# A change to a kernel

A Trainium2 kernel in raw Bass. Each change is traced through the code before it is run; then its result is given, and at the end why.

## The inputs

The reference program's inputs, by name, type and shape:

~~~text
L0_attn_hidden_states: float32 [1, 1024, 512]
L0_attn_up_w: float32 [128, 512]
L0_attn_gate_w: float32 [128, 512]
L0_attn_local_point: float32 [128]
L0_attn_local_approx_output: float32 [512, 128]
L0_attn_fuse_weight: float32 [512, 128, 6]
L0_attn_discount_factor: float32 [6]
L0_attn_ffn_gate_w: float32 [1248, 512]
L0_attn_ffn_up_w: float32 [1248, 512]
L0_attn_ffn_down_w: float32 [512, 1248]
L0_ffn_w1: float32 [1792, 512]
L0_ffn_w1_scale: float32 [14, 4]
L0_ffn_w3: float32 [1792, 512]
L0_ffn_w3_scale: float32 [14, 4]
L0_ffn_w2: float32 [512, 1792]
L0_ffn_w2_scale: float32 [4, 14]
L1_attn_Wq: float32 [512, 512]
L1_attn_bq: float32 [512]
L1_attn_Wk: float32 [512, 512]
L1_attn_bk: float32 [512]
L1_attn_Wv: float32 [512, 512]
L1_attn_bv: float32 [512]
L1_attn_Wo: float32 [512, 512]
L1_attn_bo: float32 [512]
L1_ffn_W: float32 [512, 512]
L1_ffn_b: float32 [512]
L1_ffn_Wq: float32 [256, 512]
L1_ffn_Wk: float32 [256, 512]
L1_ffn_A: float32 [8, 16, 512]
L1_ffn_Bm: float32 [8, 512, 16]
L2_ffn_weight: float32 [512, 512]
L2_ffn_bias: float32 [512]
L2_ffn_gate_w: float32 [8, 512]
L2_ffn_in_channel_scale: float32 [8, 512]
L2_ffn_out_channel_scale: float32 [8, 512]
L3_attn_Wq: float32 [4096, 512]
L3_attn_Wk: float32 [1024, 512]
L3_attn_Wv: float32 [1024, 512]
L3_attn_Wo: float32 [512, 4096]
L3_ffn_gate: float32 [8, 16]
L3_ffn_kernel: float32 [512, 512]
L3_ffn_bias: float32 [512]
L3_ffn_lora_A: float32 [16, 32, 512]
L3_ffn_lora_B: float32 [16, 512, 32]
L3_ffn_lora_A_shared: float32 [32, 512]
L3_ffn_lora_B_shared: float32 [512, 32]
~~~

## The kernel

This version passes the check below. Parts that the changes do not touch are left out, as marked.

~~~python
import numpy as np
import concourse.bass as bass
from concourse import mybir
F32 = mybir.dt.float32
F32R = mybir.dt.float32r
ALU = mybir.AluOpType
ACT = mybir.ActivationFunctionType
AX = mybir.AxisListType.X
P = 128
T = 1024
D = 512
TT = T // P
KT = D // P
HT = TT // 2
HALF = T // 2
CHUNK = 3 * D
PA = 2 * D
# ... lines 18 to 54 left out
        for half in halves:
# ... lines 56 to 84 left out
    for c, after in zip(calls, calls[1:] + [None]):
# ... lines 86 to 88 left out
class Chain:
    def __init__(self, eng, sem):
        self.eng, self.sem, self.value = eng, sem, 0
# ... lines 92 to 96 left out
    def link(self, ins):
        self.sig(ins)
        self.wait()
# ... lines 100 to 106 left out
def build(nc, inp, x_in, out, layers=ORDER):
# ... lines 108 to 110 left out
    def sem(name):
        if name not in sems:
            sems[name] = nc.alloc_semaphore(name)
        return sems[name]
# ... lines 115 to 188 left out
    spec = a("spec", [P, 4, HALF])
    sq = a("sq", [P, 4, HALF])
    power_hi = a("power_hi", [P, 2, HALF], F32R)
    power_lo = a("power_lo", [P, 2, HALF], F32R)
    power_sum = a("power_sum", [P, 2, HALF])
    nyq_hi = a("nyq_hi", [P, HALF], F32R)
    nyq_lo = a("nyq_lo", [P, HALF], F32R)
# ... lines 196 to 201 left out
    cross = a("cross", [P, 4, HALF])
    mix = a("mix", [P, 4, HALF])
    mix_hi = a("mix_hi", [P, 4, HALF], F32R)
    mix_lo = a("mix_lo", [P, 4, HALF], F32R)
# ... lines 206 to 269 left out
    Y = nc.alloc_psum_tensor("Y", [P, 4, D], F32)
    W = nc.alloc_psum_tensor("W", [P, 4, D], F32)
    def mm3(o, a_hi, a_lo, b_hi, b_lo, start, stop):
        nc.tensor.matmul(o, a_hi, b_hi, start=start, stop=False)
        nc.tensor.matmul(o, a_lo, b_hi, start=False, stop=False)
        return nc.tensor.matmul(o, a_hi, b_lo, start=False, stop=stop)
# ... lines 276 to 307 left out
        def sem(self, name):
            return sem(f"{self.m.tag}_{name}")
# ... lines 310 to 319 left out
        def row(self, u, q, lo=0, hi=None):
# ... lines 321 to 330 left out
    with nc.Block() as block:
# ... lines 332 to 394 left out
        def _(pool):
            nc.gpsimd.memset(minus_half[:, :], -0.5).then_inc(sem("pool_const"), 1)
            def split_lo(c, slot, sign=False, w_hi=w_hi, w_lo=w_lo, to=None):
                to = slot if to is None else to
                for part, lo, hi in (("a", 0, PA), ("b", PA, CHUNK)):
# ... lines 400 to 403 left out
                    else:
                        nc.gpsimd.tensor_tensor(w_lo[to][:, lo:hi], raw[:, slot, lo:hi], w_hi[to][:, lo:hi].bitcast(F32),
                                                ALU.subtract).then_inc(sem(f"w_lo_{part}"), 1)
# ... lines 407 to 438 left out
            def attention(c):
# ... lines 440 to 449 left out
                def phase(g, qt):
                    ph = Phase(c, g, qt)
                    def pad(u):
# ... lines 453 to 455 left out
                        for v, src in zip(m.v_pad[u % 2], (m.v_hi, m.v_lo)):
                            nc.gpsimd.tensor_tensor(v[:, :, old:old + HD1], m.zero[:, :, :], m.zero[:, :, :], ALU.add)
                            ins = nc.gpsimd.tensor_copy(v[:, 0:ph.nkb, new:new + HD1], src[:, 0:ph.nkb, new:new + HD1].bitcast(F32))
                        ins.then_inc(ph.sem("pad"), 1)
                    def normalise(u, q):
# ... lines 461 to 463 left out
                        nc.gpsimd.tensor_tensor(v, v, m.rinv[:, ph.sum_at(row)].broadcast_to((P, n)), ALU.mult)\
                            .then_inc(ph.sem("norm_pool"), 1)
                    def lo(i):
                        split_lo(ph.chunk + i, (c.cb + i) % 2, w_hi=m.w_hi, w_lo=m.w_lo, to=ph.w_slot(i))
                    if qt == 0:
                        lo(1)
                    if c.kind == ATT3:
                        for t in range(HT):
                            pool.wait_ge(ph.sem("by_sin"), ph.tiles + (t + 1))
                            rot = m.rot[t % 2][:, :, :].rearrange("p h d -> p (h d)")
                            nc.gpsimd.tensor_tensor(rot, rot, m.by_sin[:, :, :].rearrange("p h d -> p (h d)"), ALU.add)\
# ... lines 475 to 505 left out
        def _(act):
            n_scaled = [0]
            def split_hi(c, part, loop=None):
# ... lines 509 to 520 left out
                lo, hi = (0, PA) if part == "a" else (PA, CHUNK)
                nc.scalar.activation(w_hi[slot][:, lo:hi], raw[:, slot, lo:hi], ACT.Sign if sign else ACT.Copy)\
                    .then_inc(sem(f"w_hi_{part}"), 1)
            def turn(n, half):
                for t in range(HT):
                    act.wait_ge(sem("turned"), n * HT + t + 1)
                    nc.scalar.activation(xt_hi[:, :, tok(half, t):tok(half, t) + P],
                                         W[:, t % 2, :].rearrange("p (k q) -> p k q", k=KT), ACT.Copy).then_inc(sem("xt_hi"), 1)
            def gate0_terms(c, ms):
                for m in ms:
                    act.wait_ge(*((sem("term"), ORDERS * c.n + m) if m else (sem("up_copied"), c.n + 1)))
                    kw = {} if m == 0 else dict(scale=coef[:, m - 1:m])
                    nc.scalar.activation(term_hi[m][:, :], term[:, m, :], ACT.Copy if m == 0 else ACT.Identity, **kw)\
                        .then_inc(sem("term_hi"), 1)
            def gated_call(c):
                steps, cb, _ = gated(c)
                if c.kind == GATE0:
                    split_hi(cb, "a")
                    act.wait_ge(sem("w_free_a"), cb)
                    nc.scalar.activation(term[:, 0, :], W[:, 0, :], ACT.Copy).then_inc(sem("up_copied"), 1)
                    gate0_terms(c, [0])
                    split_hi(cb, "b")
                def step(i, j=None):
# ... lines 544 to 546 left out
                    act.wait_ge(sem("w_free_a"), off * 2 + (cb + i + 1))
                    nc.scalar.activation(s_buf[:, p, :], W[:, 2 * p, :], ACT.Silu).then_inc(sem("silu"), 1)
                    act.wait_ge(sem("h"), off * 2 + (c.sb + i + 1))
                    nc.scalar.activation(h_hi[p][:, :], h_buf[:, p, :], ACT.Copy).then_inc(sem("h_hi"), 1)
# ... lines 551 to 569 left out
            def ffn1_call(c):
                cb = c.cb
                split(cb + 1)
                split(cb + 2)
                act.wait_ge(sem("w_free_a"), cb + 2)
                nc.scalar.activation(q_sb[:, :, :], W[:, :, 0:EXP1 * DK1], ACT.Copy).then_inc(sem("q_copied"), 1)
                nc.scalar.activation(h1[:, :, :], Y[:, 0, :].rearrange("p (e r) -> p e r", r=RANK1), ACT.Copy)\
                    .then_inc(sem("h1_copied"), 1)
                split(cb + 3)
                act.wait_ge(sem("score1"), c.n + 1)
                nc.scalar.activation(soft1[:, :, :], score1[:, :, :], ACT.Exp, scale=DK1 ** -0.5).then_inc(sem("exp1"), 1)
                act.wait_ge(sem("wh_turned"), c.n + 1)
                nc.scalar.activation(wht_hi[:, :], W[:, 0, :], ACT.Copy).then_inc(sem("wht_hi"), 1)
                split(cb + 4)
            def ffn2_call(c):
                if c.first:
                    act.wait_ge(sem("aux"), c.aux)
                    nc.scalar.activation(small2_hi[:, :], small2[:, :], ACT.Copy)
                    nc.scalar.activation(chan_hi[0:E2, :], chan[0:E2, :], ACT.Copy).then_inc(sem("chan_hi"), 1)
                split(c.cb + 1)
                act.wait_ge(sem("logit"), c.n + 1)
                nc.scalar.activation(route[:, :, :], logit[:, :, :], ACT.Exp).then_inc(sem("exp2"), 1)
                act.wait_ge(sem("route_turned"), c.n + 1)
                nc.scalar.activation(rt_hi[0:E2, :], W[0:E2, 1, :], ACT.Copy).then_inc(sem("rt_hi"), 1)
                turn(c.ts[1], c.half)
                act.wait_ge(sem("out_scale"), c.n + 1)
                nc.scalar.activation(out_sc[:, :, :], W[:, :, :], ACT.Copy).then_inc(sem("out_sc"), 1)
                split(c.cb + 2)
            def att2_call(c):
                cb = c.cb
# ... lines 600 to 610 stand in the diff
                    nc.scalar.activation(corr[:, t, 0:D], W[:, t, :], ACT.Copy).then_inc(sem("corr"), 1)
                for t in range(HT):
                    act.wait_ge(sem("nmax2"), c.n * HT + t + 1)
# ... lines 614 to 621 stand in the diff
                    split(c.cb + 1)
                    act.wait_ge(sem("gmat"), c.n // 2 + 1)
                    nc.scalar.activation(gmat_hi[:, :], gmat[:, :, :].rearrange("p b r -> p (b r)"), ACT.Copy).then_inc(sem("gmat_hi"), 1)
                    split(c.cb + 2)
                    act.wait_ge(sem("eff"), c.n + 1)
                    nc.scalar.activation(aeff_hi[:, :, :], W[:, :, 0:B3 * R3], ACT.Copy).then_inc(sem("eff_hi"), 1)
                    split(c.cb + 3)
                    act.wait_ge(sem("eff"), c.n + 2)
                    nc.scalar.activation(beff_hi[:, :, :], Y[:, 0:2, :], ACT.Copy).then_inc(sem("eff_hi"), 1)
                split(c.mb + 1)
                act.wait_ge(sem("h3"), c.n + 1)
                nc.scalar.activation(h3_hi[:, :], h3[:, :], ACT.Copy)
                nc.scalar.activation(hs_hi[:, :], W[0:R3, 1, :], ACT.Copy).then_inc(sem("h3_hi"), 1)
                split(c.mb + 2)
            def attention(c):
                m = att[c.kind]
                def phase(g, qt):
                    ph = Phase(c, g, qt)
                    def hi(i):
                        slot = (c.cb + i) % 2
                        for part in "ab":
                            act.wait_ge(sem(f"raw{slot}"), g * (16 * m.ch // 2) + 16 * ((c.cb + i) // 2 + 1))
                            act.wait_ge(sem(f"w_free_{part}"), ph.chunk + (i + 1 - m.ch))
                            lo, hi_ = (0, PA) if part == "a" else (PA, CHUNK)
                            nc.scalar.activation(m.w_hi[ph.w_slot(i)][:, lo:hi_], raw[:, slot, lo:hi_], ACT.Copy)\
                                .then_inc(sem(f"w_hi_{part}"), 1)
                    def project1(t):
                        s, tt = t % 2, qt * HT + t
                        act.wait_ge(ph.sem("qkv"), ph.tiles + (t + 1))
                        for i, dst in ((0, m.q_parts[s][:, :, :, 0, :]), (1, m.k_parts[s][:, :, 0, :, :])):
                            src = m.qkv[:, s, i, :, :].rearrange("p h (one d) -> p h one d", one=1)
                            nc.scalar.activation(dst, src.broadcast_to((P, m.heads, 2, HD1)), ACT.Copy)
                        nc.scalar.activation(m.v_hi[:, tt, :], m.qkv[:, s, 2, :, :].rearrange("p h d -> p (h d)"), ACT.Copy)\
                            .then_inc(ph.sem("parts_hi"), 1)
                    def turned1(t):
                        act.wait_ge(ph.sem("qk_turned"), ph.tiles + (t + 1))
                        nc.scalar.activation(m.q[:, :, t * P:(t + 1) * P], Y[:, 0, :].rearrange("p (h q) -> p h q", q=P), ACT.Copy,
                                             scale=HD1 ** -0.5).then_inc(ph.sem("q_out"), 1)
                    def project3(t):
                        s, tt = t % 2, qt * HT + t
                        act.wait_ge(ph.sem("by_sin"), ph.tiles + (t + 1))
                        nc.scalar.activation(m.v_hi[:, tt, :], W[:, 2 * s + 1, P:2 * P], ACT.Copy).then_inc(ph.sem("v_hi"), 1)
                    def turned3(t):
                        tt = qt * HT + t
                        act.wait_ge(ph.sem("qk_turned"), ph.tiles + (t + 1))
                        nc.scalar.activation(m.q_hi[:, :, t * P:(t + 1) * P], Y[:, 0, :].rearrange("p (h q) -> p h q", q=P), ACT.Copy)
                        nc.scalar.activation(m.k_hi[:, tt * P:(tt + 1) * P], Y[:, 1, 0:P], ACT.Copy, scale=HD3 ** -0.5)\
# ... lines 669 to 677 left out
                    def upper(u, j):
# ... lines 679 to 681 left out
                        nc.scalar.activation(m.pt_hi[s][:, ph.cols(j):HALF], Y[:, s, ph.cols(j):HALF], ACT.Copy).then_inc(ph.sem("pt_hi"), 1)
                    def out(u):
# ... lines 684 to 686 left out
                        nc.scalar.activation(m.o_raw, Y[:, AV, :], ACT.Copy).then_inc(ph.sem("o_out"), 1)
                    def out_hi(u):
                        act.wait_ge(ph.sem("o_out"), ph.units + (u + 1))
                        nc.scalar.activation(m.o_hi[:, u, :], m.o_raw, ACT.Copy).then_inc(ph.sem("o_hi"), 1)
# ... lines 691 to 717 left out
                    else:
                        act.wait_ge(ph.sem("out"), ph.no + 1)
                        nc.scalar.activation(m.o_hi[:, 0, :], m.out[:, :], ACT.Copy).then_inc(ph.sem("o_hi"), 1)
# ... lines 721 to 732 left out
            nc.scalar.activation(ident_r[:, :], ident[:, :], ACT.Copy)
            nc.scalar.activation(mask_r[:, :], mask[:, :], ACT.Copy).then_inc(sem("const_r"), 1)
# ... lines 735 to 743 left out
        def _(dve):
            chain = Chain(dve, sem("dve"))
            xc = [0]
            def measure(half):
                for t in range(HT):
                    ins = nc.vector.bn_stats(stats[:, t, :], x[:, half * HT + t, :])
                chain.link(ins)
                for t in range(HT):
                    ins = nc.vector.bn_aggr(mv[:, t, :], stats[:, t, :])
                chain.link(ins)
                nc.vector.tensor_scalar(var_eps[:, :], mv[:, :, 1], EPS, None, ALU.add).then_inc(sem("var_ready"), 1)
            def turn_in(ln, half):
                dve.wait_ge(sem("rstd"), ln + 1)
                for t in range(HT):
                    nc.vector.tensor_scalar(xn[:, t, :], x[:, half * HT + t, :], mv[:, t, 0:1], rstd[:, t:t + 1],
                                            ALU.subtract, ALU.mult).then_inc(sem("turn_in"), 1)
            def turn(n, half):
                for t in range(HT):
                    dve.wait_ge(sem("xt_hi"), n * HT + t + 1)
                    sl = slice(tok(half, t), tok(half, t) + P)
                    nc.vector.tensor_tensor(xt_lo[:, :, sl], W[:, t % 2, :].rearrange("p (k q) -> p k q", k=KT),
                                            xt_hi[:, :, sl].bitcast(F32), ALU.subtract).then_inc(sem("xt_lo"), 1)
# ... lines 766 to 774 left out
            def scale(n, j=None, of=0):
# ... lines 776 to 780 left out
                nc.vector.tensor_tensor(v, v, sc.broadcast_to((P, 3 * KT, P)), ALU.mult).then_inc(sem("scaled"), 1)
            def residual(half, coef_, name, count):
                dve.wait_ge(sem(name), count)
                for t in range(HT):
                    nc.vector.scalar_tensor_tensor(x[:, half * HT + t, :], Y[:, t, :], coef_, x[:, half * HT + t, :],
                                                   ALU.mult, ALU.add).then_inc(sem("x_ready"), 1)
                    xc[0] += 1
            def term_lo_of(c, ms):
                for m in ms:
                    dve.wait_ge(sem("term_hi"), (ORDERS + 1) * c.n + m + 1)
                    if m == 0:
                        ins = nc.vector.tensor_tensor(term_lo[0][:, :], term[:, 0, :], term_hi[0][:, :].bitcast(F32), ALU.subtract)
                    else:
                        ins = nc.vector.scalar_tensor_tensor(term_lo[m][:, :], term[:, m, :], coef[:, m - 1:m],
                                                             term_hi[m][:, :].bitcast(F32), ALU.mult, ALU.subtract)
                    ins.then_inc(sem("term_lo"), 1)
            def gated_call(c):
                steps, cb, after = gated(c)
                def step(i, j=None):
# ... lines 800 to 802 left out
                    nc.vector.tensor_tensor(h_buf[:, p, :], W[:, 2 * p + 1, :], s_buf[:, p, :], ALU.mult).then_inc(sem("h"), 1)
                    dve.wait_ge(sem("h_hi"), off * 2 + (c.sb + i + 1))
                    nc.vector.tensor_tensor(h_lo[p][:, :], h_buf[:, p, :], h_hi[p][:, :].bitcast(F32), ALU.subtract)\
                        .then_inc(sem("h_lo"), 1)
                def power(m):
                    ins = nc.vector.tensor_tensor(term[:, m, :], term[:, m - 1, :], delta[:, :], ALU.mult)
                    if m == 5:
                        chain.link(ins)
                        ins = nc.vector.tensor_tensor(term[:, m, :], term[:, m, :], near[:, :], ALU.mult)
                    ins.then_inc(sem("term"), 1)
                    dve.wait_ge(sem("term"), ORDERS * c.n + m)
                if c.kind == GATE0:
# ... lines 815 to 817 left out
                    dve.wait_ge(sem("w_free_a"), cb)
                    chain.link(nc.vector.tensor_scalar(delta[:, :], W[:, 1, :], lpoint[:, 0:1], None, ALU.subtract))
                    dve.wait_ge(sem("up_copied"), c.n + 1)
                    chain.link(nc.vector.tensor_scalar(near[:, :], delta[:, :], -THD, None, ALU.is_ge))
                    nc.vector.scalar_tensor_tensor(near[:, :], delta[:, :], THD, near[:, :], ALU.is_le, ALU.mult)\
# ... lines 823 to 826 left out
                    for m in (1, 2):
                        power(m)
                    term_lo_of(c, (1, 2))
                    step(1)
                    for m in (3, 4, 5, 6):
                        power(m)
# ... lines 833 to 851 left out
                residual(c.half, 0.5 if c.kind == FFN0 else 1.0, "w_free_b", cb + steps + after)
            def add_bias(c, bias):
# ... lines 854 to 857 left out
                chain.link(nc.vector.scalar_tensor_tensor(xs, b, 0.5, xs, ALU.mult, ALU.add))
            def over(ap, n):
                return ap.rearrange("p (m one) -> p m one", one=1).broadcast_to((ap.shape[0], ap.shape[1], n))
            def ffn1_call(c):
                add_bias(c, bias1)
                dve.wait_ge(sem("q_copied"), c.n + 1)
                chain.link(nc.vector.tensor_tensor(prod[:, :, :].rearrange("p (t e) d -> p t (e d)", t=HT), W[:, :, EXP1 * DK1:D],
                                                   q_sb[:, :, :], ALU.mult))
                s2 = score1[:, :, :].rearrange("p t e -> p (t e)")
                chain.link(nc.vector.tensor_reduce(s2, prod[:, :, :], AX, ALU.add))
                chain.link(nc.vector.tensor_reduce(top1[:, :], score1[:, :, :], AX, ALU.max))
                nc.vector.tensor_tensor(score1[:, :, :], score1[:, :, :], over(top1[:, :], EXP1), ALU.subtract).then_inc(sem("score1"), 1)
                dve.wait_ge(sem("exp1"), c.n + 1)
                chain.link(nc.vector.tensor_reduce(top1[:, :], soft1[:, :, :], AX, ALU.add))
                chain.link(nc.vector.reciprocal(top1[:, :], top1[:, :]))
                chain.link(nc.vector.tensor_tensor(soft1[:, :, :], soft1[:, :, :], over(top1[:, :], EXP1), ALU.mult))
                dve.wait_ge(sem("h1_copied"), c.n + 1)
                nc.vector.tensor_tensor(wh[:, :, :], h1[:, :, :], over(soft1[:, :, :].rearrange("p t e -> p (t e)"), RANK1), ALU.mult)\
                    .then_inc(sem("wh"), 1)
                dve.wait_ge(sem("wht_hi"), c.n + 1)
                nc.vector.tensor_tensor(wht_lo[:, :], W[:, 0, :], wht_hi[:, :].bitcast(F32), ALU.subtract).then_inc(sem("wht_lo"), 1)
                prepare(c)
                residual(c.half, 0.5, "w_free_a", c.cb + 4)
            def ffn2_call(c):
                add_bias(c, bias2)
                if c.first:
                    dve.wait_ge(sem("chan_hi"), c.n // 2 + 1)
                    nc.vector.tensor_tensor(small2_lo[:, :], small2[:, :], small2_hi[:, :].bitcast(F32), ALU.subtract)
                    nc.vector.tensor_tensor(chan_lo[0:E2, :], chan[0:E2, :], chan_hi[0:E2, :].bitcast(F32), ALU.subtract)\
                        .then_inc(sem("chan_lo"), 1)
                dve.wait_ge(sem("logits"), c.n + 1)
                lg = W[:, 0, 0:HT * E2].rearrange("p (t e) -> p t e", e=E2)
                chain.link(nc.vector.tensor_reduce(top2[:, :], lg, AX, ALU.max))
                nc.vector.tensor_tensor(logit[:, :, :], lg, over(top2[:, :], E2), ALU.subtract).then_inc(sem("logit"), 1)
                dve.wait_ge(sem("exp2"), c.n + 1)
                chain.link(nc.vector.tensor_reduce(top2[:, :], route[:, :, :], AX, ALU.add))
                chain.link(nc.vector.reciprocal(top2[:, :], top2[:, :]))
                nc.vector.tensor_tensor(route[:, :, :], route[:, :, :], over(top2[:, :], E2), ALU.mult).then_inc(sem("route"), 1)
                dve.wait_ge(sem("rt_hi"), c.n + 1)
                nc.vector.tensor_tensor(rt_lo[0:E2, :], W[0:E2, 1, :], rt_hi[0:E2, :].bitcast(F32), ALU.subtract).then_inc(sem("rt_lo"), 1)
                for t in range(HT):
                    dve.wait_ge(sem("in_scale"), c.n * HT + t + 1)
                    nc.vector.tensor_tensor(xn[:, t, :], W[:, t, :], xn[:, t, :], ALU.mult).then_inc(sem("turn_in"), 1)
                turn(c.ts[1], c.half)
                prepare(c)
                dve.wait_ge(sem("out_sc"), c.n + 1)
                dve.wait_ge(sem("w_free_a"), c.cb + 2)
                for t in range(HT):
                    ins = nc.vector.tensor_tensor(scaled_y[:, t, :], Y[:, t, :], out_sc[:, t, :], ALU.mult)
                chain.link(ins)
                for t in range(HT):
                    xs = x[:, c.half * HT + t, :]
                    nc.vector.scalar_tensor_tensor(xs, scaled_y[:, t, :], 0.5, xs, ALU.mult, ALU.add).then_inc(sem("x_ready"), 1)
                    xc[0] += 1
# ... lines 912 to 924 stand in the diff
                    nc.vector.tensor_scalar(nmax2[:, t:t + 1], top8[:, t, 0:1], -1.0, None, ALU.mult).then_inc(sem("nmax2"), 1)
                    chain.link(nc.vector.memset(top8[:, t, TOPK:8], NONE))
                    chain.sig(nc.vector.match_replace(marked[:, t, 0:D + 2], top8[:, t, :], corr[:, t, 0:D + 2], BIG))
                chain.wait()
                for t in range(HT):
                    dve.wait_ge(sem("ex2"), c.n * HT + t + 1)
                    ins = nc.vector.scalar_tensor_tensor(ex2[:, t, :], marked[:, t, 0:D], BIG, ex2[:, t, :], ALU.is_equal, ALU.mult,
                                                         accum_out=sum2[:, t:t + 1])
                    chain.sig(ins)
                chain.wait()
                chain.link(nc.vector.reciprocal(sum2[:, :], sum2[:, :]))
                for t in range(HT):
# ... lines 937 to 951 stand in the diff
                add_bias(c, bias3)
                if c.first:
                    g = over(gate_rep[:, :], R3)
                    r = same_rank[:, :].rearrange("p (one r) -> p one r", one=1).broadcast_to((P, 4 * B3, R3))
                    nc.vector.tensor_tensor(gmat[:, :, :], g, r, ALU.mult).then_inc(sem("gmat"), 1)
                    dve.wait_ge(sem("gmat_hi"), c.n // 2 + 1)
                    nc.vector.tensor_tensor(gmat_lo[:, :], gmat[:, :, :].rearrange("p b r -> p (b r)"), gmat_hi[:, :].bitcast(F32),
                                            ALU.subtract).then_inc(sem("gmat_lo"), 1)
                    dve.wait_ge(sem("eff_hi"), c.n + 1)
                    nc.vector.tensor_tensor(aeff_lo[:, :, :], W[:, :, 0:B3 * R3], aeff_hi[:, :, :].bitcast(F32), ALU.subtract)\
                        .then_inc(sem("eff_lo"), 1)
                    dve.wait_ge(sem("eff_hi"), c.n + 2)
                    nc.vector.tensor_tensor(beff_lo[:, :, :], Y[:, 0:2, :], beff_hi[:, :, :].bitcast(F32), ALU.subtract)\
                        .then_inc(sem("eff_lo"), 1)
                dve.wait_ge(sem("down3"), c.n + 1)
                nc.vector.tensor_tensor(h3[:, :], W[:, 0, :], own_block[:, :], ALU.mult).then_inc(sem("h3"), 1)
                dve.wait_ge(sem("h3_hi"), c.n + 1)
                nc.vector.tensor_tensor(h3_lo[:, :], h3[:, :], h3_hi[:, :].bitcast(F32), ALU.subtract)
                nc.vector.tensor_tensor(hs_lo[:, :], W[0:R3, 1, :], hs_hi[:, :].bitcast(F32), ALU.subtract).then_inc(sem("h3_lo"), 1)
                prepare(c)
                residual(c.half, 0.5, "w_free_b", c.mb + 2)
            def attention(c):
                m = att[c.kind]
                if c.kind == ATT1:
                    dve.wait_ge(sem("aux"), c.aux)
                    b = m.bias_o[:, :].rearrange("p (one d) -> p one d", one=1).broadcast_to((P, TT, D))
                    dve.wait_ge(sem("turn_in"), (c.ts[1] + 1) * HT)
                    chain.link(nc.vector.tensor_tensor(x[:, :, :], x[:, :, :], b, ALU.add))
                else:
                    dve.wait_ge(sem("aux"), c.aux)
                def phase(g, qt):
# ... lines 983 to 985 left out
                    def project1(t):
# ... lines 987 to 991 left out
                        nc.vector.tensor_tensor(qkv, W[:, 2 * s, 0:n], b, ALU.add).then_inc(ph.sem("qkv"), 1)
                        dve.wait_ge(ph.sem("parts_hi"), ph.tiles + (t + 1))
                        for i, hi, dst in ((0, m.q_parts[s][:, :, :, 0, :], m.q_parts[s][:, :, :, 1, :]),
                                           (1, m.k_parts[s][:, :, 0, :, :], m.k_parts[s][:, :, 1, :, :])):
                            src = m.qkv[:, s, i, :, :].rearrange("p h (one d) -> p h one d", one=1)
                            nc.vector.tensor_tensor(dst, src.broadcast_to((P, m.heads, 2, HD1)), hi.bitcast(F32), ALU.subtract)
                        nc.vector.tensor_tensor(m.v_lo[:, tt, :], m.qkv[:, s, 2, :, :].rearrange("p h d -> p (h d)"),
                                                m.v_hi[:, tt, :].bitcast(F32), ALU.subtract).then_inc(ph.sem("v_lo"), 1)
                    def turned1(t):
                        tt = qt * HT + t
                        dve.wait_ge(ph.sem("qk_turned"), ph.tiles + (t + 1))
                        nc.vector.tensor_copy(m.k[:, :, tt * P:(tt + 1) * P], Y[:, 1, :].rearrange("p (h q) -> p h q", q=P))\
                            .then_inc(ph.sem("k_out"), 1)
                    def project3(t):
# ... lines 1006 to 1015 left out
                        nc.vector.tensor_tensor(m.rot[s][:, :, :].rearrange("p h (two d) -> p (h two) d", two=2), qk.rearrange("p (h d) -> p h d", d=HD3 // 2),
                                                cos.broadcast_to((P, 2 * H, HD3 // 2)), ALU.mult)
                        nc.vector.scalar_tensor_tensor(out2[:, :, 0, :], pair[:, :, 1, :], -1.0, sin, ALU.mult, ALU.mult)
                        nc.vector.tensor_tensor(out2[:, :, 1, :], pair[:, :, 0, :], sin, ALU.mult).then_inc(ph.sem("by_sin"), 1)
                        dve.wait_ge(ph.sem("v_hi"), ph.tiles + (t + 1))
                        nc.vector.tensor_tensor(m.v_lo[:, tt, :], W[:, 2 * s + 1, P:2 * P], m.v_hi[:, tt, :].bitcast(F32), ALU.subtract)\
                            .then_inc(ph.sem("v_lo"), 1)
                    def turned3(t):
# ... lines 1024 to 1026 left out
                        nc.vector.tensor_tensor(m.q_lo[:, :, q], Y[:, 0, :].rearrange("p (h q) -> p h q", q=P),
                                                m.q_hi[:, :, q].bitcast(F32), ALU.subtract)
                        nc.vector.scalar_tensor_tensor(m.k_lo[:, kk], Y[:, 1, 0:P], HD3 ** -0.5, m.k_hi[:, kk].bitcast(F32),
                                                       ALU.mult, ALU.subtract).then_inc(ph.sem("k_out"), 1)
# ... lines 1031 to 1035 left out
                    def inverse(row):
# ... lines 1037 to 1039 left out
                        if qt == 0 or row < HT:
                            dve.wait_ge(ph.sem("rinv"), ph.rows + (row + 1))
                            v = ph.row(row // HT, row % HT)
                            nc.vector.tensor_scalar(v, v, inv, None, ALU.mult).then_inc(ph.sem("norm_dve"), 1)
                    def lower(u, j):
# ... lines 1045 to 1048 left out
                        nc.vector.tensor_tensor(m.pt_lo[s][:, q], Y[:, s, q], m.pt_hi[s][:, q].bitcast(F32), ALU.subtract)\
                            .then_inc(ph.sem("pt_lo"), 1)
                    def out_lo(u):
# ... lines 1052 to 1054 left out
                        nc.vector.tensor_tensor(m.o_lo[:, i, :], src, m.o_hi[:, i, :].bitcast(F32), ALU.subtract)\
# ... lines 1056 to 1086 left out
                    if c.kind == ATT1:
                        dve.wait_ge(ph.sem("av"), ph.units + m.heads)
                        nc.vector.tensor_tensor(m.out[:, :], Y[:, AV, :], m.out[:, :], ALU.mult).then_inc(ph.sem("out"), 1)
                        dve.wait_ge(ph.sem("out"), ph.no + 1)
                    out_lo(m.heads - 1)
                    for t in range(HT):
                        dve.wait_ge(ph.sem("wo"), ph.no * HT + (t + 1))
                        xs = x[:, qt * HT + t, :]
                        nc.vector.tensor_tensor(xs, Y[:, 2 + t % 2, :], xs, ALU.add).then_inc(sem("x_ready"), 1)
# ... lines 1096 to 1122 left out
        def _(pe):
# ... lines 1124 to 1132 left out
            def xt(half, k, lo=0, hi=HALF):
                return (xt_hi[:, k, half * HALF + lo:half * HALF + hi], xt_lo[:, k, half * HALF + lo:half * HALF + hi])
# ... lines 1135 to 1137 left out
            def gated_call(c):
                steps, cb, after = gated(c)
                def up(i, j=None):
# ... lines 1141 to 1147 left out
                    for g in range(2):
                        for k in range(KT):
                            w = slice((g * KT + k) * P, (g * KT + k + 1) * P)
                            ins = mm3(W[:, 2 * p + g, :], w_hi[s][:, w], w_lo[s][:, w], *xt(c.half, k), k == 0, k == KT - 1)
                    ins.then_inc(sem("w_free_a"), 1)
                def down(i, j=None):
# ... lines 1154 to 1157 left out
                    last = i == steps - 1 and not after and j is None
                    for t in range(HT):
                        q = slice(t * P, (t + 1) * P)
                        ins = mm3(Y[:, t, :], h_hi[p][:, q], h_lo[p][:, q], w_hi[s][:, PA:CHUNK], w_lo[s][:, PA:CHUNK],
                                  i == 0 and c.kind == FFN0, last)
                    ins.then_inc(sem("w_free_b"), 1)
                def terms(chunk, lo, m, start, stop, signal):
                    s = chunk % 2
                    pe.wait_ge(sem("term_lo"), (ORDERS + 1) * c.n + m + 1)
                    for t in range(HT):
                        q = slice(t * P, (t + 1) * P)
                        ins = mm3(Y[:, t, :], term_hi[m][:, q], term_lo[m][:, q], w_hi[s][:, lo:lo + D], w_lo[s][:, lo:lo + D],
# ... lines 1170 to 1172 left out
                if c.kind == GATE0:
                    s = (cb - 1) % 2
                    pe.wait_ge(sem("w_lo_a"), cb)
                    for g in range(2):
                        for k in range(KT):
                            w = slice((g * KT + k) * P, (g * KT + k + 1) * P)
                            ins = mm3(W[:, g, :], w_hi[s][:, w], w_lo[s][:, w], *xt(c.half, k), k == 0, k == KT - 1)
                    ins.then_inc(sem("w_free_a"), 1)
                up(0)
                y_free(c)
                if c.kind == GATE0:
                    pe.wait_ge(sem("w_lo_b"), cb)
                    terms(cb - 1, PA, 0, True, False, "w_free_b")
# ... lines 1186 to 1192 left out
                if c.kind == GATE0:
                    for q in range(2):
# ... lines 1195 to 1197 left out
                        terms(chunk, D, 3 * q + 2, False, False, "w_free_a")
                        pe.wait_ge(sem("w_lo_b"), chunk + 1)
                        terms(chunk, PA, 3 * q + 3, False, q == 1, "w_free_b")
            def parts(chunk, lo, hi, rows=P):
                s = chunk % 2
                return w_hi[s][0:rows, lo:hi], w_lo[s][0:rows, lo:hi]
# ... lines 1204 to 1207 left out
            def ffn1_call(c):
                cb = c.cb
                for chunk, part, ks in ((cb, "a", (0, 1)), (cb, "b", (2,)), (cb + 1, "a", (3,))):
                    ready(chunk, part)
                    for t in range(HT):
                        for k in ks:
                            lo = PA if part == "b" else (k % 3) * D
                            ins = mm3(W[:, t, :], *xt(c.half, k, *blk(t)), *parts(chunk, lo, lo + D), k == 0, k == 3)
# ... lines 1216 to 1218 left out
                for t in range(HT):
                    for k in range(KT):
                        ins = mm3(Y[:, 0, t * P:(t + 1) * P], *xt(c.half, k, *blk(t)), *parts(cb + 1, D + k * P, D + (k + 1) * P),
                                  k == 0, k == KT - 1)
                ins.then_inc(sem("w_free_a"), 1)
                for chunk, part, ks in ((cb + 1, "b", (0,)), (cb + 2, "a", (1, 2)), (cb + 2, "b", (3,))):
                    ready(chunk, part)
                    for t in (1, 2, 3, 0):
                        if chunk == cb + 1 and t == 0:
                            pe.wait_ge(sem("h1_copied"), c.n + 1)
                        for k in ks:
                            lo = PA if part == "b" else (k - 1) * D
                            ins = mm3(Y[:, t, :], *xt(c.half, k, *blk(t)), *parts(chunk, lo, lo + D), k == 0, False)
# ... lines 1232 to 1239 left out
                for t in range(HT):
                    lo, hi = blk(t)
                    ins = mm3(Y[:, t, :], wht_hi[:, lo:hi], wht_lo[:, lo:hi], *parts(cb + 3, 0, D), False, True)
                ins.then_inc(sem("w_free_a"), 1)
                pe.wait_ge(sem("w_free_b"), cb + 3)
                pe.sem_inc(sem("w_free_b"), 1)
            def ffn2_call(c):
                pe.wait_ge(sem("chan_lo"), c.n // 2 + 1)
                for t in range(HT):
                    for k in range(KT):
                        w = slice(k * E2, (k + 1) * E2)
                        ins = mm3(W[:, 0, t * E2:(t + 1) * E2], *xt(c.half, k, *blk(t)), small2_hi[:, w], small2_lo[:, w],
                                  k == 0, k == KT - 1)
                ins.then_inc(sem("logits"), 1)
                pe.wait_ge(sem("route"), c.n + 1)
                for t in range(HT):
                    ins = nc.tensor.transpose(W[0:E2, 1, t * P:(t + 1) * P], route[:, t, :], ident[:, :])
                ins.then_inc(sem("route_turned"), 1)
                pe.wait_ge(sem("rt_lo"), c.n + 1)
                for t in range(HT):
                    lo, hi = blk(t)
                    mm3(W[:, t, :], rt_hi[0:E2, lo:hi], rt_lo[0:E2, lo:hi], chan_hi[0:E2, 0:D], chan_lo[0:E2, 0:D], True, True)\
                        .then_inc(sem("in_scale"), 1)
                turn(c.ts[1])
                for t in range(HT):
                    lo, hi = blk(t)
                    ins = mm3(W[:, t, :], rt_hi[0:E2, lo:hi], rt_lo[0:E2, lo:hi], chan_hi[0:E2, D:], chan_lo[0:E2, D:], True, True)
                ins.then_inc(sem("out_scale"), 1)
                y_free(c)
                for chunk, part, ks in ((c.cb, "a", (0, 1)), (c.cb, "b", (2,)), (c.cb + 1, "a", (3,))):
                    ready(chunk, part)
                    for t in range(HT):
                        for k in ks:
                            lo = PA if part == "b" else (k % 3) * D
                            x_hi, x_lo = xt(c.half, k, *blk(t))
                            w = w_hi[chunk % 2][:, lo:lo + D]
                            nc.tensor.matmul(Y[:, t, :], x_hi, w, start=k == 0, stop=False)
                            ins = nc.tensor.matmul(Y[:, t, :], x_lo, w, start=False, stop=k == 3)
                    ins.then_inc(sem(f"w_free_{part}"), 1)
                pe.wait_ge(sem("w_free_b"), c.cb + 1)
                pe.sem_inc(sem("w_free_b"), 1)
# ... lines 1281 to 1299 stand in the diff
                    ins.then_inc(sem(f"w_free_{part}"), 1)
                ready(cb + 2, "a")
                for t in range(HT):
                    q = slice(*blk(t))
# ... lines 1304 to 1316 stand in the diff
                    if signal:
                        ins.then_inc(sem(f"w_free_{part}"), 1)
            def ffn3_call(c):
                if c.first:
                    cb = c.cb
                    where = lambda k: ((cb, "a", 0), (cb, "a", D), (cb, "b", PA), (cb + 1, "a", 0), (cb + 1, "a", D), (cb + 1, "b", PA),
                                       (cb + 2, "a", 0), (cb + 2, "a", D))[k]
                    pe.wait_ge(sem("gmat_lo"), c.n // 2 + 1)
                    G = B3 * R3
                    for k in range(4):
                        chunk, part, lo = where(k)
                        ready(chunk, part)
                        for j in range(KT):
                            ins = mm3(W[:, j, 0:G], *parts(chunk, lo + j * P, lo + (j + 1) * P), gmat_hi[:, k * G:(k + 1) * G],
                                      gmat_lo[:, k * G:(k + 1) * G], k == 0, k == 3)
                        if k in (1, 2):
                            ins.then_inc(sem(f"w_free_{part}"), 1)
                    ins.then_inc(sem("eff"), 1)
                    y_free(c)
                    for k in range(4):
                        chunk, part, lo = where(4 + k)
                        ready(chunk, part)
                        for g in range(2):
                            q = slice(k * G + g * P, k * G + (g + 1) * P)
                            ins = mm3(Y[:, g, :], gmat_hi[:, q], gmat_lo[:, q], *parts(chunk, lo, lo + D), k == 0, k == 3)
                        if k < 2:
                            ins.then_inc(sem(f"w_free_{part}"), 1)
                    ins.then_inc(sem("eff"), 1)
                    pe.wait_ge(sem("eff"), c.n + 2)
                    pe.sem_inc(sem("w_free_a"), 1)
                    pe.sem_inc(sem("w_free_b"), 1)
# ... lines 1348 to 1351 left out
                for k in range(KT):
                    mm3(W[:, 0, :], aeff_hi[:, k, hb], aeff_lo[:, k, hb], *xt(c.half, k), k == 0, k == 3)
                for k in range(KT):
                    lo = D + k * R3
                    ins = mm3(W[0:R3, 1, :], *parts(mb + 1, lo, lo + R3), *xt(c.half, k), k == 0, k == 3)
                ins.then_inc(sem("down3"), 1)
                y_free(c)
                for chunk, part, ks in ((mb, "a", (0, 1)), (mb, "b", (2,)), (mb + 1, "a", (3,))):
                    ready(chunk, part)
                    for t in range(HT):
                        for k in ks:
                            lo = PA if part == "b" else (k % 3) * D
                            ins = mm3(Y[:, t, :], *xt(c.half, k, *blk(t)), *parts(chunk, lo, lo + D), k == 0, False)
# ... lines 1365 to 1367 left out
                for t in range(HT):
                    q = slice(*blk(t))
                    mm3(Y[:, t, :], h3_hi[:, q], h3_lo[:, q], beff_hi[:, c.half, :], beff_lo[:, c.half, :], False, False)
                    ins = mm3(Y[:, t, :], hs_hi[:, q], hs_lo[:, q], *parts(mb + 1, PA, CHUNK, R3), False, True)
                ins.then_inc(sem("w_free_b"), 1)
            def attention(c):
                m = att[c.kind]
                def phase(g, qt):
# ... lines 1376 to 1385 left out
                    def project(t):
# ... lines 1387 to 1390 left out
                        for k in range(KT):
                            if c.kind == ATT1:
                                w = part_(0, k * 384, (k + 1) * 384)
                                ins = mm3(W[:, 2 * s, 0:384], *xt(half, k, *q), *w, k == 0, k == KT - 1)
                            else:
                                lo = (k % 2) * 768
                                w = part_(k // 2, lo, lo + D)
                                mm3(W[:, 2 * s, :], *xt(half, k, *q), *w, k == 0, k == KT - 1)
                                w = part_(k // 2, lo + D, lo + 768)
                                ins = mm3(W[:, 2 * s + 1, 0:256], *xt(half, k, *q), *w, k == 0, k == KT - 1)
                        ins.then_inc(ph.sem("proj"), 1)
                    def turned(t):
                        if t:
                            pe.wait_ge(ph.sem("k_out"), ph.tiles + t)
                        if c.kind == ATT1:
# ... lines 1406 to 1408 left out
                            for b, src in ((0, m.q_parts[t % 2]), (1, m.k_parts[t % 2])):
                                v = src[:, :, :, :, :].rearrange("p h a b d -> p (h a b d)").bitcast(F32)
                                for i in range(4):
                                    ins = nc.tensor.transpose(Y[:, b, i * P:(i + 1) * P], v[:, i * P:(i + 1) * P], ident[:, :])
                        else:
                            pe.wait_ge(ph.sem("rot"), ph.tiles + (t + 1))
                            for h in range(m.heads + 1):
                                ins = nc.tensor.transpose(Y[:, h // 4, (h % 4) * P:(h % 4 + 1) * P], m.rot[t % 2][:, h, :], ident[:, :])
                        ins.then_inc(ph.sem("qk_turned"), 1)
                    def scores(u, q):
# ... lines 1419 to 1422 left out
                        for b in range(i // 4 + 1):
# ... lines 1424 to 1429 left out
                            else:
                                qq = slice(q * P, (q + 1) * P)
                                mm3(out_, m.q_hi[:, u, qq], m.q_lo[:, u, qq], m.k_hi[:, lo:hi], m.k_lo[:, lo:hi], True, not diag)
                        nc.tensor.matmul(W[:, 2 * s + b, i * P - lo:hi - lo], ident_r[:, :], mask_r[:, :], start=False, stop=True)\
                            .then_inc(ph.sem("scores"), 1)
                    def turn_p(u, j):
# ... lines 1436 to 1444 left out
                        for q in range(ph.cols(j) // P, HT):
                            ins = nc.tensor.transpose(Y[:, b % PT_SLOTS, q * P:(q + 1) * P], ph.row(u, q, j * P, (j + 1) * P), ident[:, :])
                        ins.then_inc(ph.sem("p_turned"), 1)
                    def values(u, j):
# ... lines 1449 to 1461 left out
                        ins = mm3(Y[:, AV, lo:HALF], v_hi[:, j, :], v_lo[:, j, :], m.pt_hi[s][:, lo:HALF], m.pt_lo[s][:, lo:HALF], start, stop)
# ... lines 1463 to 1511 left out
                    for t in range(HT):
# ... lines 1513 to 1515 left out
                        for h in range(n):
                            w = part_(first + h // 3, (h % 3) * D, (h % 3 + 1) * D)
                            ins = mm3(Y[:, 2 + t % 2, :], m.o_hi[:, h, t * P:(t + 1) * P], m.o_lo[:, h, t * P:(t + 1) * P], *w, h == 0, h == n - 1)
# ... lines 1519 to 1634 left out
~~~

## The check

Each version is built for the chip and then run in the instruction-level simulator with its race detector on. The run must end, and the outputs must be finite and agree with the reference within bounds. A version can fail by a data race, a semaphore race, a deadlock, NaN or inf, wrong values, a read of memory that it has not written, or a refusal by the build. The simulator fills memory that was never written with NaN and refuses most reads of bytes that still belong to an earlier tile. The race detector takes semaphore waits and drains, with what follows from them, as order. Queue order serves between TensorE's matmuls and transposes, except in the row-tile case below; on another engine it does not order a compute instruction's write after an earlier compute instruction's read, whatever the distance. It also counts as data races, when nothing orders them, two engines on one PSUM bank and 32-partition quadrant, reads included; two matmuls from different row tiles of one tiling mode into one bank and quadrant; and two Pool instructions in which different Q7 cores both read or both write the same 16 partitions, the cores being counted from each operand's start partition. A wait on an engine's compute instruction covers its earlier compute instructions. Most reads of SBUF or PSUM bytes last written under another tensor's name are refused, padding included.

## Change 1, to the kernel above

~~~diff
--- before.py
+++ after.py
@@ -600,11 +600,14 @@
                 split(cb + 1)
                 split(cb + 2)
                 act.wait_ge(sem("spectrum"), 2 * c.n + 1)
+                for f in range(2):
+                    nc.scalar.activation(sq[:, f:4:2, :], Y[:, f:4:2, :], ACT.Square).then_inc(sem("sq"), 1)
+                act.wait_ge(sem("sq"), 2 * c.n + 1)
+                nc.scalar.activation(nyq_hi[0:1, :], sq[0:1, 2, :], ACT.Copy)
+                for f in range(2):
+                    act.wait_ge(sem("power"), 2 * c.n + f + 1)
+                    nc.scalar.activation(power_hi[:, f, :], power_sum[:, f, :], ACT.Copy).then_inc(sem("power_hi"), 1)
                 nc.scalar.activation(spec[:, :, :], Y[:, :, :], ACT.Copy).then_inc(sem("spec"), 1)
-                nc.scalar.activation(sq[:, :, :], Y[:, :, :], ACT.Square).then_inc(sem("sq"), 1)
-                act.wait_ge(sem("power"), c.n + 1)
-                nc.scalar.activation(power_hi[:, :, :], power_sum[:, :, :], ACT.Copy)
-                nc.scalar.activation(nyq_hi[0:1, :], sq[0:1, 2, :], ACT.Copy).then_inc(sem("power_hi"), 1)
                 split(cb + 3)
                 act.wait_ge(sem("correlated"), c.n + 1)
                 for t in range(HT):
@@ -614,8 +617,9 @@
                     nc.scalar.activation(ex2[:, t, :], W[:, t, :], ACT.Exp, bias=nmax2[:, t:t + 1]).then_inc(sem("ex2"), 1)
                 turn(c.ts[1], c.half)
                 split(cb + 4)
-                act.wait_ge(sem("mix"), c.n + 1)
-                nc.scalar.activation(mix_hi[:, :, :], mix[:, :, :], ACT.Copy).then_inc(sem("mix_hi"), 1)
+                for f in range(4):
+                    act.wait_ge(sem("mix"), 4 * c.n + f + 1)
+                    nc.scalar.activation(mix_hi[:, f, :], mix[:, f, :], ACT.Copy).then_inc(sem("mix_hi"), 1)
                 split(cb + 5)
             def ffn3_call(c):
                 if c.first:
@@ -912,13 +916,19 @@
             def att2_call(c):
                 dve.wait_ge(sem("turn_in"), (c.ts[0] + 1) * HT)
                 nc.vector.memset(corr[:, :, D:D + 2], NONE)
-                dve.wait_ge(sem("sq"), c.n + 1)
-                chain.link(nc.vector.tensor_tensor(power_sum[:, :, :], sq[:, 0:2, :], sq[:, 2:4, :], ALU.add))
-                nc.vector.tensor_copy(power_sum[0:1, 0, :], sq[0:1, 0, :]).then_inc(sem("power"), 1)
-                dve.wait_ge(sem("power_hi"), c.n + 1)
-                dve.wait_ge(sem("power"), c.n + 1)
-                nc.vector.tensor_tensor(power_lo[:, :, :], power_sum[:, :, :], power_hi[:, :, :].bitcast(F32), ALU.subtract)
-                nc.vector.tensor_tensor(nyq_lo[0:1, :], sq[0:1, 2, :], nyq_hi[0:1, :].bitcast(F32), ALU.subtract).then_inc(sem("power_lo"), 1)
+                for f in range(2):
+                    dve.wait_ge(sem("sq"), 2 * c.n + f + 1)
+                    ins = nc.vector.tensor_tensor(power_sum[:, f, :], sq[:, f, :], sq[:, f + 2, :], ALU.add)
+                    if f == 0:
+                        chain.link(ins)
+                        ins = nc.vector.tensor_copy(power_sum[0:1, 0, :], sq[0:1, 0, :])
+                    ins.then_inc(sem("power"), 1)
+                for f in range(2):
+                    dve.wait_ge(sem("power_hi"), 2 * c.n + f + 1)
+                    if f == 0:
+                        nc.vector.tensor_tensor(nyq_lo[0:1, :], sq[0:1, 2, :], nyq_hi[0:1, :].bitcast(F32), ALU.subtract)
+                    nc.vector.tensor_tensor(power_lo[:, f, :], power_sum[:, f, :], power_hi[:, f, :].bitcast(F32), ALU.subtract)\
+                        .then_inc(sem("power_lo"), 1)
                 for t in range(HT):
                     dve.wait_ge(sem("corr"), c.n * HT + t + 1)
                     chain.link(nc.vector.max(top8[:, t, :], corr[:, t, 0:D]))
@@ -937,15 +947,25 @@
                     nc.vector.tensor_scalar(xn[:, t, :], ex2[:, t, :], sum2[:, t:t + 1], None, ALU.mult).then_inc(sem("turn_in"), 1)
                 turn(c.ts[1], c.half)
                 dve.wait_ge(sem("spectrum"), 2 * c.n + 2)
-                nc.vector.tensor_tensor(sq[:, :, :], Y[:, :, :], spec[:, :, :], ALU.mult)
-                nc.vector.tensor_tensor(cross[:, 0:2, :], Y[:, 0:2, :], spec[:, 2:4, :], ALU.mult)
-                chain.link(nc.vector.tensor_tensor(cross[:, 2:4, :], Y[:, 2:4, :], spec[:, 0:2, :], ALU.mult))
-                nc.vector.tensor_tensor(mix[:, 0:2, :], sq[:, 0:2, :], sq[:, 2:4, :], ALU.add)
-                chain.link(nc.vector.tensor_tensor(mix[:, 2:4, :], cross[:, 2:4, :], cross[:, 0:2, :], ALU.subtract))
-                nc.vector.tensor_copy(mix[0:1, 0, :], sq[0:1, 0, :])
-                nc.vector.tensor_copy(mix[0:1, 2, :], sq[0:1, 2, :]).then_inc(sem("mix"), 1)
-                dve.wait_ge(sem("mix_hi"), c.n + 1)
-                nc.vector.tensor_tensor(mix_lo[:, :, :], mix[:, :, :], mix_hi[:, :, :].bitcast(F32), ALU.subtract).then_inc(sem("mix_lo"), 1)
+                def mix_lo_of(f):
+                    dve.wait_ge(sem("mix_hi"), 4 * c.n + f + 1)
+                    nc.vector.tensor_tensor(mix_lo[:, f, :], mix[:, f, :], mix_hi[:, f, :].bitcast(F32), ALU.subtract)\
+                        .then_inc(sem("mix_lo"), 1)
+                for f in range(4):
+                    if f < 2:
+                        chain.link(nc.vector.tensor_tensor(sq[:, f:4:2, :], W[:, f:4:2, :], spec[:, f:4:2, :], ALU.mult))
+                        ins = nc.vector.tensor_tensor(mix[:, f, :], sq[:, f, :], sq[:, f + 2, :], ALU.add)
+                    else:
+                        nc.vector.tensor_tensor(cross[:, f - 2, :], W[:, f - 2, :], spec[:, f, :], ALU.mult)
+                        chain.link(nc.vector.tensor_tensor(cross[:, f, :], W[:, f, :], spec[:, f - 2, :], ALU.mult))
+                        ins = nc.vector.tensor_tensor(mix[:, f, :], cross[:, f, :], cross[:, f - 2, :], ALU.subtract)
+                    if f in (0, 2):
+                        chain.link(ins)
+                        ins = nc.vector.tensor_copy(mix[0:1, f, :], sq[0:1, f, :])
+                    ins.then_inc(sem("mix"), 1)
+                    if f:
+                        mix_lo_of(f - 1)
+                mix_lo_of(3)
                 prepare(c)
                 residual(c.half, 1.0, "w_free_b", c.cb + 5)
             def ffn3_call(c):
@@ -1281,19 +1301,19 @@
                 pe.wait_ge(sem("out_sc"), c.n + 1)
             def att2_call(c):
                 cb = c.cb
-                def transform(pieces, last):
+                def transform(to, pieces):
                     for k, (chunk, part, lo, signal) in enumerate(pieces):
                         ready(chunk, part)
                         for f in range(4):
-                            ins = mm3(Y[:, f, :], *parts(chunk, lo + f * P, lo + (f + 1) * P), *xt(c.half, k), k == 0, k == 3)
+                            ins = mm3(to[:, f, :], *parts(chunk, lo + f * P, lo + (f + 1) * P), *xt(c.half, k), k == 0, k == 3)
                         if signal:
                             ins.then_inc(sem(signal), 1)
                     return ins
                 y_free(c)
-                transform([(cb, "a", 0, None), (cb, "a", D, "w_free_a"), (cb, "b", PA, "w_free_b"), (cb + 1, "a", 0, "spectrum")], None)
-                pe.wait_ge(sem("power_lo"), c.n + 1)
+                transform(Y, [(cb, "a", 0, None), (cb, "a", D, "w_free_a"), (cb, "b", PA, "w_free_b"), (cb + 1, "a", 0, "spectrum")])
                 for part, lo, f in (("a", D, 0), ("b", PA, 1)):
                     ready(cb + 1, part)
+                    pe.wait_ge(sem("power_lo"), 2 * c.n + f + 1)
                     for t in range(HT):
                         q = slice(*blk(t))
                         ins = mm3(W[:, t, :], power_hi[:, f, q], power_lo[:, f, q], *parts(cb + 1, lo, lo + D), f == 0, False)
@@ -1304,13 +1324,14 @@
                     ins = mm3(W[:, t, :], nyq_hi[0:1, q], nyq_lo[0:1, q], *parts(cb + 2, 0, D, 1), False, True)
                 ins.then_inc(sem("correlated"), 1)
                 turn(c.ts[1])
-                transform([(cb + 2, "a", D, "w_free_a"), (cb + 2, "b", PA, "w_free_b"), (cb + 3, "a", 0, None),
-                           (cb + 3, "a", D, "w_free_a")], None)
+                transform(W, [(cb + 2, "a", D, "w_free_a"), (cb + 2, "b", PA, "w_free_b"), (cb + 3, "a", 0, None),
+                              (cb + 3, "a", D, "w_free_a")])
                 pe.wait_ge(sem("w_free_a"), cb + 4)
                 pe.sem_inc(sem("spectrum"), 1)
-                pe.wait_ge(sem("mix_lo"), c.n + 1)
+                pe.wait_ge(sem("spec"), c.n + 1)
                 for f, (chunk, part, lo, signal) in enumerate([(cb + 3, "b", PA, 1), (cb + 4, "a", 0, 0), (cb + 4, "a", D, 1), (cb + 4, "b", PA, 1)]):
                     ready(chunk, part)
+                    pe.wait_ge(sem("mix_lo"), 4 * c.n + f + 1)
                     for t in range(HT):
                         q = slice(*blk(t))
                         ins = mm3(Y[:, t, :], mix_hi[:, f, q], mix_lo[:, f, q], *parts(chunk, lo, lo + D), f == 0, f == 3)
~~~

### Trace

1. Hunks in order.
- ACT, first half: `sq` is made in two strided pieces from `Y[:, f:4:2, :]`. `nyq_hi` moves ahead of `power_hi`, which is now per f. The `spec` copy moves last.
- ACT, second half: `mix_hi` in four pieces, semaphore `mix` at 4 per call.
- DVE, first half: `power_sum` and `power_lo` per f, with `nyq_lo` inside f=0.
- DVE, second half: products read `W` instead of `Y`, and `mix`/`mix_lo` go per f, skewed by one.
- PE: `transform(to, pieces)`; the power wait becomes per f.
- PE: the second transform goes to W, with a new wait on `spec` and per-f waits on `mix_lo`.

2. Square pieces. f=0 reads Y banks {0,2} and writes sq {0,2}; f=1 takes {1,3}. Together they cover 0..3 once. ACT may read PSUM, and the destination is SBUF. Per call `sq` gains 2, and DVE waits for 2n+1 and 2n+2. At n=0 the f=0 add reads sq 0 and 2, both from the first piece. While ACT writes slots 1,3, DVE reads 0,2, so the bytes are disjoint.

3. Does `nyq_hi[0:1, :]` see finished data? It reads ACT's own `sq[0:1, 2, :]`, and `act.wait_ge(sem("sq"), 2 * c.n + 1)` precedes it. Slot 2 belongs to f=0, so 2n+1 is enough. `nyq_hi` carries no increment of its own now. DVE reads it after `power_hi` 2n+1, an increment on a later ACT instruction, and that wait covers earlier ones.

4. power_sum. For f=0 the add is linked through `chain`, then the row-0 copy overwrites and increments `power`. For f=1 the add increments directly. The counts are 2n+1 and 2n+2, and ACT waits exactly those. DVE's `power_lo` reads its own `power_sum[:, f, :]` after `power_hi` 2n+f+1, which ACT issued after `power` 2n+f+1, so read-after-write is ordered. `nyq_lo` precedes the f=0 `power_lo` increment.

5. PE correlation. At f=0 it waits `power_lo` 2n+1 and reads hi/lo 0; at f=1 it waits 2n+2. The nyquist matmul comes later and reads `nyq_hi`/`nyq_lo`, covered by 2n+1 (nyq_hi through DVE's wait on ACT). Start flags are `f == 0` in each of four banks, unchanged.

6. Can ACT and PE lock each other here? ACT does both splits, then squares, power_hi 1 and 2, spec, and only then `split(cb + 3)`. PE's f=1 step needs `power_lo` 2, which needs `power_hi` 2, before that split. DVE issues both sums before waiting on `power_hi`. There is no cycle.

7. Who orders `spec` for DVE, now that it comes after `power_hi`? The old cover was `sq`, and after it `power_hi`; neither covers it now. DVE later waits `sem("corr")`, incremented by ACT copies placed after the spec copy in ACT's stream. A wait on these covers spec, well before `W * spec`.

8. Y between the halves. ACT reads Y in the squares and in spec, possibly while PE writes W: different banks. PE next writes Y in the mix matmuls, behind `pe.wait_ge(sem("spec"), c.n + 1)`. Spec gains 1 per call, and it follows the squares on ACT. Closed for both data and bank sharing.

9. Is W free when `transform(W, ...)` starts at bank 0? Earlier readers are ACT `corr`, ACT Exp, and ACT/DVE `turn` on banks 0,1. Exp of tile t precedes `ex2`, then DVE's `xn` and `turn_in`, which PE's turn must consume to transpose. The last `xt_hi`/`xt_lo` reads of W rest on PE's `turn`, whose body is left out. The transform needs all tokens of `xt_lo` as operand, since `*xt(c.half, k)` spans HALF, so the operand order, when present, is also the order after DVE's last W read; ffn2 likewise writes W straight after its turn.

10. W to DVE. The fourth transform piece signals `w_free_a`; PE waits cb+4 and increments `spectrum`. DVE waits 2n+2, so all four banks are complete. Each f has its own 2 KiB bank with start at k=0, so no group clears another. The DVE products have one PSUM input and one SBUF input, which is legal. PE writes only Y during these reads, and ACT has only SBUF work in `mix_hi`.

11. When may W be written again? The last read is `cross[:, 3, :]` at f=3, linked. PE must pass `mix_lo` 4n+4, incremented after it, before leaving the call. `prepare(c)` also follows. Closed.

12. Mix by hand.
- f=0: sq {0,2} linked, mix0 = sq0+sq2, linked, row 0 gets sq0.
- f=1: sq {1,3} linked, mix1 = sq1+sq3, mix_lo 0.
- f=2: cross0 = W0·spec2, cross2 = W2·spec0, linked; the link covers the unlinked earlier one. mix2 = cross2−cross0, linked, row 0 gets sq2.
- f=3: cross1 = W1·spec3, cross3 = W3·spec1, mix3 = cross3−cross1, mix_lo 2, then mix_lo 3.

The old formulas agree slot by slot.

13. Is overwriting sq safe on DVE, where queue order does not protect a write after a read? Its power_sum reads precede `power`, which returns through `power_hi`. The `nyq_lo` read precedes `power_lo`, which returns through PE `correlated`, ACT `corr` and DVE's wait. ACT's `nyq_hi` read is covered by `power_hi`. f=1 touches slots 1,3 only, away from mix0's reads.

14. Mix counts. DVE increments once per f, ACT waits 4n+1..4n+4, `mix_lo_of(f)` waits `mix_hi` 4n+f+1, PE waits 4n+f+1. DVE never waits for a mix_hi whose mix is unissued: `mix_lo_of(0)` stands after mix1. ACT reaches `split(cb + 5)` after all four, while PE's f=0 frees cb+3 "b". No cycle.

15. Next call, n=1. ACT rewrites sq and spec after having waited mix 4, behind all DVE reads of them. cross1 and cross3 reads by mix3 return through `mix_hi` 4. DVE's `mix_lo` reads of mix return through PE and `spectrum`. PE's reads of mix_hi, mix_lo, power_hi and power_lo precede the next call's `spectrum` increment. Each semaphore has one printed incrementer, except `spectrum`, both of whose increments come from PE with the wait on `w_free_a` between.

16. Weighing. No fault was met. The riskiest new access is DVE's read of `spec` after the copy moved behind `power_hi`; `dve.wait_ge(sem("corr"), c.n * HT + t + 1)` closes it. Next is the W transform after the turn, which partly rests on left-out lines. The forecast is a pass.

Verdict before the run: it passes the check (chance of passing: 88 in 100).

### Result

The version passed the check.

## Why change 1 passed

A near version failed with a data race:

~~~text
RaceCondition: Single-core race (core 0)
READ(a2_sq_118) without proper synchronization with prior op WRITE(a2_sq_118) which is Activation instruction #1266, but this READ is only synchronized with Activation instructions through #1262.
Prior Instruction I-3062 : ACT Activation wait:S[spectrum]>=1 out=[dt.float32@a2_sq_118_set:[[2048, 128], [1024, 2], [1, 512]]] in=[dt.float32@Y_set:[[2048, 128], [1024, 2], [1, 512]], 0, 1, 0] func=ActivationFunctionType.Square  update:S[sq]++1
Current Instruction I-3064 : ACT Activation out=[dt.float32r@a2_nyq_hi_122_set:[[512, 1], [1, 512]]] in=[dt.float32@a2_sq_118_set+1024:[[2048, 1], [1, 512]], 0, 1, 0] func=ActivationFunctionType.Copy 
~~~

From that version to this one (the hunks that bear on the fault; 3 others are left out):

~~~diff
--- before.py
+++ after.py
@@ -603,4 +603,5 @@
                 for f in range(2):
                     nc.scalar.activation(sq[:, f:4:2, :], Y[:, f:4:2, :], ACT.Square).then_inc(sem("sq"), 1)
+                act.wait_ge(sem("sq"), 2 * c.n + 1)
                 nc.scalar.activation(nyq_hi[0:1, :], sq[0:1, 2, :], ACT.Copy)
                 for f in range(2):
~~~

The easiest place to break is the short ACT sequence that makes `nyq_hi`. `nc.scalar.activation(nyq_hi[0:1, :], sq[0:1, 2, :], ACT.Copy)` reads slot 2 of `sq`, which the f=0 Square wrote on the same engine. The old order had `act.wait_ge(sem("power"), c.n + 1)` in between, which ordered the copy through DVE. The change moves the copy ahead of every `power` wait, so `act.wait_ge(sem("sq"), 2 * c.n + 1)` has to do that work. The f=0 piece covers slots 0 and 2, so 2n+1 is enough.

The near version lacks only that wait at this place. Its message names the pair: I-3062, the Square into `a2_sq_118` with two slots at step 1024, and I-3064, the `nyq_hi` copy reading at +1024. The read was synchronized only through #1262, while the Square is #1266. The rule is the check's: the detector takes waits and drains as order. On ACT, queue order alone did not serve.

The move to `W` also holds. `pe.wait_ge(sem("spec"), c.n + 1)` keeps the mix matmuls off `Y` until ACT has read it, and `mix_lo` 4n+4 follows DVE's last read of `W`. DVE's own read of the later `spec` copy is covered by `corr`.

The trace in hindsight. The forecast was right, and step 3 decided it: it names the exact wait whose absence raced in the near version. Steps 7, 8 and 11 close the reordered `spec` and the use of `W`. Step 15 is too wide with "Each semaphore has one printed incrementer, except `spectrum`": `w_free_a` is also incremented at several printed places, in `transform` and in the correlation loop among them, all on PE. Nothing rests on it. Step 9 leaned on the left-out body of PE's `turn`, and on a comparison with ffn2. The pass settles that doubt for the simulator; no chip run is shown.

To carry over. When an instruction is moved ahead of a cross-engine wait, check whether that wait was also what ordered it after an earlier write on its own ACT queue, and whether a wait covering that write still stands before it.
